# A change to a kernel

A Trainium2 kernel in raw Bass. Each change is traced through the code before it is run; then its result is given, and at the end why.

## The inputs

From the reference program:

~~~python
kernel_name = 'mk_conv_preact_d1_conv_nchw512_015b0d'
_drawn_inputs = setup_inputs
def setup_inputs(seed: int = 0):
    np.random.seed(seed)
    _w = jnp.asarray
    def _rec_inputs():
        import jax
        import jax.numpy as jnp
        _gk = jax.random.key(seed)
        x = -0.0001732 + 1 * jax.random.normal(jax.random.fold_in(_gk, 1), (4, 512, 48, 48), jnp.float32)
        return x
    x = _rec_inputs()
    def _L0_conv_setup():
        import jax, jax.numpy as jnp
        import numpy as np
        HEADS = 8
        key = jax.random.key(seed)
        ks = jax.random.split(key, 6)
        b, c, w, h = (4, 512, 48, 48)
        qc, vc = (512, 512)
        s = 1.0 / np.sqrt(c)
        return {'x': jax.random.normal(ks[0], (b, c, w, h), dtype=jnp.float32), 'Wq': jax.random.normal(ks[1], (qc, c), dtype=jnp.float32) * s, 'Wk': jax.random.normal(ks[2], (qc, c), dtype=jnp.float32) * s, 'Wv': jax.random.normal(ks[3], (vc, c), dtype=jnp.float32) * s, 'Wsc': jax.random.normal(ks[4], (vc, c), dtype=jnp.float32) * s, 'gamma': jax.random.normal(ks[5], (1, vc, 1, 1), dtype=jnp.float32)}
    _L0_conv_all = _L0_conv_setup()
    _L0_conv_in = {k: v for k, v in _L0_conv_all.items() if k in ('Wq', 'Wk', 'Wv', 'Wsc', 'gamma', )}
    del _L0_conv_all
    return {
        "x": x,
        "L0_conv_Wq": _L0_conv_in["Wq"],
        "L0_conv_Wk": _L0_conv_in["Wk"],
        "L0_conv_Wv": _L0_conv_in["Wv"],
        "L0_conv_Wsc": _L0_conv_in["Wsc"],
        "L0_conv_gamma": _L0_conv_in["gamma"],
    }
def setup_inputs(seed=0):
    import zlib
    import numpy as np
    out = dict(_drawn_inputs(seed))
    spreads = {}
    factors = {}
    for name, (base, spread) in spreads.items():
        noise = np.random.default_rng([zlib.crc32(name.encode()), seed]).standard_normal(out[name].shape)
        drawn = base * np.exp(spread * noise) if base else spread * noise
        out[name] = jnp.asarray(drawn.astype(out[name].dtype))
    for name, factor in factors.items():
        out[name] = (out[name] * factor).astype(out[name].dtype)
    return out
~~~

## The kernel

This version passes the check below. Parts that the changes do not touch are left out, as marked.

~~~python
from contextlib import ExitStack
import concourse.bass as bass
from concourse import mybir
F32 = mybir.dt.float32
F16 = mybir.dt.float16
BF16 = mybir.dt.bfloat16
ALU = mybir.AluOpType
ACT = mybir.ActivationFunctionType
AX = mybir.AxisListType
P = 128
BATCH, C, N = 4, 512, 48 * 48
HEADS = 8
D = C // HEADS
CT = C // P
BLOCKS = HEADS // 2
CH = 384
NCH = N // CH
QT = CH // P
MT = N // P
V1 = 2 * D + 1
# ... lines 21 to 27 stand in the diff
QS = 8.0
# ... lines 29 to 38 stand in the diff
        def sb(name, shape, dt):
            return ctx.enter_context(nc.sbuf_tensor(name, shape, dt))
        def sem(name):
            return ctx.enter_context(nc.semaphore(name))
        QK = sb("QK", [P, 2, 2, 4, N], F16)
        QH, KH, QB, KB = (QK[:, :, :, i, :] for i in range(4))
        V = sb("V", [P, MT, HEADS * V1], F16)
        xh = sb("xh", [P, CT, N], F16)
        xl = sb("xl", [P, CT, N], F16)
        WT = sb("WT", [P, 4, 2, CT, C], F16)
        PE32 = sb("PE32", [P, PB, PAIR], F32)
        PLO = sb("PLO", [P, PB, PAIR], F16)
        xr = sb("xr", [P, N], F32)
        gx = sb("gx", [P, CT, CH], F32)
        attn = sb("attn", [P, N], F32)
        Oe = sb("Oe", [P, 2, QT, V1], F32)
        gam = sb("gam", [P, C], F32)
        identf = sb("identf", [P, P], F32)
        identh = sb("identh", [P, P], F16)
# ... lines 58 to 61 left out
        c16 = sb("c16", [P, 4 * MT], F16)
        cT = sb("cT", [4 * MT, P], F16)
        rc = sb("rc", [P, 2, QT, 1], F32)
        stat = sb("stat", [P, CT, NCH * 6], F32)
        mv = sb("mv", [P, CT, 2], F32)
        gn = sb("gn", [P, 11, CT], F32)
        gn_mean, gn_dev, gn_sq, gn_var, gn_ve, gn_root, gn_r, gn_a, gn_b, gn_rstd, gn_bias = (
            gn[:, i, :] for i in range(11))
# ... lines 70 to 77 stand in the diff
        s_wld = sem("s_wld")
        s_gam = sem("s_gam")
        s_d = sem("s_d")
        s_hi = sem("s_hi")
        s_dfree = sem("s_dfree")
        s_score = sem("s_score")
        s_exp = sem("s_exp")
# ... lines 85 to 87 left out
        s_mx = sem("s_mx")
        s_mxf = sem("s_mxf")
        s_oe = sem("s_oe")
        s_rc = sem("s_rc")
        s_pool = sem("s_pool")
        s_post = sem("s_post")
        s_cc = sem("s_cc")
        s_ct = sem("s_ct")
# ... lines 96 to 101 stand in the diff
        s_gh = sem("s_gh")
        s_gno = sem("s_gno")
# ... lines 104 to 109 stand in the diff
        s_gs = sem("s_gs")
        s_ld = [sem(f"s_ld{i}") for i in range(3)]
        s_add = sem("s_add")
        s_st = [sem(f"s_st{i}") for i in range(3)]
        block = ctx.enter_context(nc.Block())
        class At:
# ... lines 116 to 122 stand in the diff
                self.gn = self.gn + b
                self.ring = self.ring + b * (BLOCKS + 4)
                self.qk = self.qk + b * BLOCKS
                self.mxblk = self.mxblk + b * BLOCKS
# ... lines 127 to 143 stand in the diff
                    inside = "" if last else ("", "stats", "norm", "")[j]
                    do.attend(at, b, j, following, inside)
# ... lines 146 to 150 left out
                    if inside == "stats":
                        do.root(at)
# ... lines 153 to 161 stand in the diff
                a = At()
                a.d, a.hi, a.blk, a.gs, a.gn = at.d, at.hi, at.blk, at.gs, at.gn
                a.ring, a.qk, a.mxblk = at.ring, at.qk, at.mxblk
                return a.goto_body(b)
# ... lines 166 to 171 stand in the diff
                chunk(c, False)
# ... lines 173 to 178 stand in the diff
                if inside == "norm":
                    at.gn += 1
        @block.sync
        def _(sp):
            class Do(Phases):
                def weights(self, at):
                    for i, w in enumerate((wq, wk, wv, wsc)):
                        dst = wnat[i // 2][:, (i % 2) * CT * C:(i % 2 + 1) * CT * C]
# ... lines 187 to 235 stand in the diff
                            for h in range(2):
                                hp = slice(h * D, (h + 1) * D)
                                for lane, to, parts in ((0, 0, slice(1, 3)),
                                                        (0, 2, slice(1, 4, 2)),
# ... lines 240 to 250 stand in the diff
                    sp.wait_ge(s_ct, at.mxblk)
                    for h in range(2):
                        for r in range(2):
# ... lines 254 to 263 stand in the diff
                        self.stats(at, b + 1)
                    if inside == "norm":
# ... lines 266 to 279 left out
        def _(pe):
            def claim(at, exps=True):
                if exps and not (isinstance(at.blk, int) and at.blk == 0):
                    pe.wait_ge(s_exp, exps_before(at))
                pe.wait_ge(s_dfree, at.d)
                pe.sem_inc(s_phase, 1)
            def three(dst, terms):
                n = 0
                for lhs, rhs in terms:
                    last = pe.matmul(dst, lhs, rhs, start=n == 0, stop=n == len(terms) - 1)
                    n += 1
                return last
            PARTS3 = [(0, 0), (0, 1), (1, 0)]
            xp = (xh, xl)
            class Do(Phases):
                def weights(self, at):
                    pe.wait_ge(s_const, 5)
                    pe.wait_ge(s_wld, 64)
                    for w in range(4):
                        wn = wnat[w // 2][:, (w % 2) * CT * C:(w % 2 + 1) * CT * C].rearrange(
                            "p (t c) -> p t c", t=CT)
                        for t in range(CT):
                            n = w * CT + t
                            if n >= 2:
                                pe.wait_ge(s_dfree, n - 1)
                            for o in range(CT):
                                last = pe.transpose(SL[n % 2][:, 0, o * P:(o + 1) * P],
                                                    wn[:, o, t * P:(t + 1) * P], identf[:, :])
# ... lines 308 to 314 stand in the diff
                    pe.wait_ge(s_gv, 3 * at.gs - 2)
                    pe.matmul(SL[0][:, 0, 0:CT], gmat[:, :], mv[:, :, 0], start=True, stop=True).then_inc(s_d, 1)
# ... lines 317 to 389 stand in the diff
                        pe.wait_ge(s_pack[u], PACK * (NCH // 2) * at.qk)
                    pe.wait_ge(s_crow, 64 * at.mxblk)
                    claim(at, exps=False)
                    def weigh(q, kk, first=False):
# ... lines 394 to 408 left out
                        last.then_inc(s_pfree, 1)
                    def chunk(c, first):
# ... lines 411 to 421 stand in the diff
                                                 QB[0:D + 2, par, h, bass.ds(c * CH, CH)],
                                                 start=False, stop=True)
                            last.then_inc(s_score, 1)
                            if k >= 2:
                                weigh(q, k - 2, first)
                            elif not first:
                                weigh(q - 1, MT + k - 2)
# ... lines 429 to 450 left out
        def _(act):
            class Do(Phases):
                def weights(self, at):
                    for n in range(U_W):
                        act.wait_ge(s_d, n + 1)
                        act.activation(WT[:, n // CT, 0, n % CT, :], SL[n % 2][:, 0, :], ACT.Copy,
# ... lines 457 to 463 stand in the diff
                    act.activation(gn_root, gn_ve, ACT.Sqrt).then_inc(s_gs, 1)
# ... lines 465 to 517 stand in the diff
                        act.activation(Oe[:, :, :, :],
                                       OB[:, :, 0:QT * OW].rearrange("p h (i x) -> p h i x", x=OW)[:, :, :, 0:V1],
                                       ACT.Copy).then_inc(s_oe, 1)
                    def chunk(c, first):
                        q = at.blk * NCH + c
                        for k in range(MT):
                            if k == 2 and not first:
                                evacuate(q - 1)
                            act.wait_ge(s_score, q * MT + k + 1)
                            if not (first and k < PB):
                                act.wait_ge(s_pfree, q * MT + k - PB + 1)
                            act.activation(PE32[:, k % PB, :].rearrange("p (h n) -> p h n", h=2),
                                           SL[k % 2][:, :, 0:CH], ACT.Exp, scale=1.0 / SS).then_inc(s_exp, 1)
                            if k == 6 and inside == "norm":
                                self.norm_piece(at.gn, c)
# ... lines 533 to 541 left out
        @block.vector
# ... lines 543 to 549 stand in the diff
                    for n in range(U_W):
                        dve.wait_ge(s_hi, n + 1)
                        nc.vector.scalar_tensor_tensor(
                            out=WT[:, n // CT, 1, n % CT, :], in0=SL[n % 2][:, 0, :], scalar=WS,
# ... lines 554 to 571 stand in the diff
                    def link(ins):
# ... lines 573 to 575 left out
                    dve.wait_ge(s_gst, NCH * at.gs)
# ... lines 577 to 594 left out
                    nc.vector.tensor_scalar(gn_bias, gn_b, -1.0, None, ALU.mult).then_inc(s_rstd, 1)
# ... lines 596 to 652 stand in the diff
                    nc.vector.tensor_scalar(c16[:, 0:2 * MT], cmx[:, :], -1.0 / ONE, None, ALU.mult).then_inc(s_cc, 1)
                    dve.wait_ge(s_cc, n + 2)
                    nc.vector.scalar_tensor_tensor(out=c16[:, 2 * MT:], in0=cmx[:, :], scalar=-1.0 / ONE,
# ... lines 656 to 668 stand in the diff
                        nc.vector.tensor_tensor(
                            PLO[:, k % PB, 0:SHARE], PE32[:, k % PB, 0:SHARE],
                            PE32[:, k % PB, 0:SHARE].bitcast(BF16)[:, 1:2 * SHARE:2],
                            ALU.subtract).then_inc(s_rest, 1)
                    def chunk(c, first):
# ... lines 674 to 680 stand in the diff
                                split(q - 1, MT - 1)
                            if k == 4 and not first:
                                invert(q - 1)
                            if k == 9 and inside == "stats":
                                self.stats_piece(at.gs, c)
# ... lines 686 to 706 left out
        def _(pool):
            class Do(Phases):
                def weights(self, at):
# ... lines 710 to 715 stand in the diff
                        nc.gpsimd.affine_select(out=m[:, :], in_=m[:, :], compare_op=ALU.not_equal, fill=1.0,
# ... lines 717 to 723 left out
                    nc.gpsimd.affine_select(out=g, in_=g, compare_op=ALU.is_ge, fill=0.0, base=GROUP - 1,
                                            pattern=[[GROUP, P // GROUP], [0, GROUP]], channel_multiplier=-1
# ... lines 726 to 732 stand in the diff
                def norm_piece(self, g, c):
                    pool.wait_ge(s_gh, NCH * g + c + 1)
# ... lines 735 to 760 stand in the diff
                        step = 4 + 2 * q
                        sums = Oe[:, :, :, 0:D]
                        pool.wait_ge(s_oe, q + 1)
                        nc.gpsimd.tensor_tensor(sums, sums, Oe[:, :, :, D:2 * D], ALU.add).then_inc(s_pool, 1)
# ... lines 765 to 774 left out
                    def chunk(c, first):
                        q = at.blk * NCH + c
                        for k in range(MT):
                            pool.wait_ge(s_exp, q * MT + k + 1)
                            nc.gpsimd.tensor_tensor(
                                PLO[:, k % PB, SHARE:], PE32[:, k % PB, SHARE:],
                                PE32[:, k % PB, SHARE:].bitcast(BF16)[:, 1:2 * (PAIR - SHARE):2],
                                ALU.subtract).then_inc(s_restp, 1)
                            if k == 8 and not first:
                                weigh_by(q - 1, c - 1)
                            if k == 14 and inside == "norm":
                                self.norm_piece(at.gn, c)
# ... lines 787 to 814 left out
~~~

## The check

Each version is built for the chip and then run in the instruction-level simulator with its race detector on. The run must end, and the outputs must be finite and agree with the reference within bounds. A version can fail by a data race, a semaphore race, a deadlock, NaN or inf, wrong values, a read of memory that it has not written, or a refusal by the build. The simulator fills memory that was never written with NaN and refuses most reads of bytes that still belong to an earlier tile.

## Change 1, to the kernel above

~~~diff
--- before.py
+++ after.py
@@ -21,7 +21,7 @@
 OW = V1 + 1
 PB = 3
 PAIR = 2 * CH
-PARTS = N // PAIR
+PARTS = N // CH
 GROUP = C // 32
 EPS = 1e-5
 WS = 64.0
@@ -29,10 +29,13 @@
 ONE = 256.0
 SS = QS * QS
 UNITS = NCH * MT
+TOPS = 2 * UNITS
 PACK = 6 * 16
-SHARE = 512
+SHARE = 384
 G4 = CT * CH
-U_W, U_GN, U_SC, U_V, U_QK, U_SHIFT, U_FIN = 4 * CT, 2, CT * 3, MT, NCH, 1, 3
+U_W, U_GN, U_SC, U_V, U_QK, U_FIN = 4 * CT, 2, CT * 3, MT, NCH, 3
+OPEN_TOPS = (range(0, 7), range(7, 14), range(14, 21), range(21, 29), range(29, 36))
+Q_PARTS = ((0, 1), (1, NCH // 2))
 def build(nc, x, wq, wk, wv, wsc, gamma, out):
     ctx = ExitStack()
     with ctx:
@@ -70,8 +73,9 @@
         SL = [ctx.enter_context(nc.psum_tensor(f"SL{i}", [P, 2, 512], F32)) for i in range(2)]
         MX = ctx.enter_context(nc.psum_tensor("MX", [P, 2, 512], F32))
         OB = ctx.enter_context(nc.psum_tensor("OB", [P, 2, 512], F32))
-        stage = PE32[:, :, :].rearrange("p a n -> p (a n)")[:, 0:2 * PAIR].bitcast(F16).rearrange(
+        stage = gx[:, :, :].rearrange("p t n -> p (t n)").bitcast(F16).rearrange(
             "p (s a n) -> p s a n", s=2, a=4)
+        gx3 = (gx[:, :, :], *(t[:, 0:G4].rearrange("p (t n) -> p t n", t=CT) for t in (xr, attn)))
         wnat = [t[:, :, :].rearrange("p t n -> p (t n)").bitcast(F32) for t in (xh, xl)]
         xrc = xr[:, :].rearrange("p (s n) -> p s n", s=3)
         s_const = sem("s_const")
@@ -96,6 +100,9 @@
         s_crow = sem("s_crow")
         s_pack = [sem(f"s_pack{i}") for i in range(2)]
         s_qk = sem("s_qk")
+        s_sh = sem("s_sh")
+        s_g0 = [sem(f"s_g0{i}") for i in range(3)]
+        s_gl = sem("s_gl")
         s_gx = sem("s_gx")
         s_gst = sem("s_gst")
         s_gt = sem("s_gt")
@@ -104,6 +111,7 @@
         s_rstd = sem("s_rstd")
         s_gv = sem("s_gv")
         s_mark = sem("s_mark")
+        s_spmark = sem("s_spmark")
         s_phase = sem("s_phase")
         s_gn0 = sem("s_gn0")
         s_gn = sem("s_gn")
@@ -116,7 +124,7 @@
             def __init__(self):
                 self.d = self.hi = self.blk = self.gs = self.gn = self.ring = self.qk = self.mxblk = 0
             def goto_body(self, b):
-                self.d = self.d + b * (U_GN + U_SC + U_V + BLOCKS * (U_QK + U_SHIFT + U_FIN))
+                self.d = self.d + b * (U_GN + U_SC + U_V + BLOCKS * (U_QK + U_FIN))
                 self.hi = self.hi + b * (U_V + BLOCKS * U_QK)
                 self.blk = self.blk + b * BLOCKS
                 self.gs = self.gs + b
@@ -127,17 +135,17 @@
                 return self
         def program(eng, do):
             at = At()
-            do.stats(at)
+            do.open_stats(at)
             do.weights(at)
             do.root(at)
-            do.norm(at)
-            do.shortcut(at, 0)
-            do.values(at)
-            do.qk(at, 0)
-            do.maxima(at)
+            do.open_norm(at)
+            do.qk(at, 0, 0)
+            do.qk(at, 0, 1)
+            do.opening(at)
             do.shift_parts(at)
-            do.qk(at, 1)
+            do.qk(at, 1, 0)
             do.shift(at, 0)
+            do.qk(at, 1, 1)
             def body(b, at, last):
                 for j in range(BLOCKS):
                     following = not last or j + 1 < BLOCKS
@@ -153,9 +161,11 @@
                     if j == BLOCKS - 1 and not last:
                         do.values(at)
                     if not last or j + 2 < BLOCKS:
-                        do.qk(at, (j + 2) % BLOCKS)
+                        do.qk(at, (j + 2) % BLOCKS, 0)
                     if following:
                         do.shift(at, (j + 1) % 2)
+                    if not last or j + 2 < BLOCKS:
+                        do.qk(at, (j + 2) % BLOCKS, 1)
                     if inside != "norm":
                         do.finish(at, b, j)
             def placed(b):
@@ -166,6 +176,13 @@
             with eng.Fori(0, BATCH - 1) as b:
                 body(b, placed(b), False)
             body(BATCH - 1, placed(BATCH - 1), True)
+        def pairs(eng, part, chunks):
+            lo, hi = Q_PARTS[part]
+            if hi - lo == 1:
+                chunks(lo, 0)
+            else:
+                with eng.Fori(lo, hi) as a:
+                    chunks(a, lo)
         def attend_chunks(eng, chunk):
             chunk(0, True)
             with eng.Fori(1, NCH) as c:
@@ -173,6 +190,16 @@
         def exps_before(at):
             return at.blk * UNITS
         class Phases:
+            def qk_done(self, at, part):
+                lo, hi = Q_PARTS[part]
+                at.d += 2 * (hi - lo)
+                at.hi += 2 * (hi - lo)
+                at.qk += part
+            def opened(self, at):
+                at.d += U_SC + U_V
+                at.hi += U_V
+                at.ring += CT
+                at.mxblk += 1
             def inside(self, at, inside):
                 if inside == "stats":
                     at.gs += 1
@@ -187,49 +214,74 @@
                         sp.dma_start(dst.rearrange("p (t c) -> p t c", t=CT),
                                      w.rearrange("(t p) c -> p t c", p=P)).then_inc(s_wld, 16)
                     sp.dma_start(gam[:, :], gamma.partition_broadcast(P)).then_inc(s_gam, 16)
-                def pieces(self, b, g, done, before):
-                    if not (isinstance(before[1], int) and before[1] == 0):
-                        sp.wait_ge(*before)
+                def pieces(self, b, done, before):
                     rows = x[bass.ds(b * C, C), :].rearrange("(t p) n -> p t n", p=P)
-                    def chunk(c, first):
-                        if not first:
-                            sp.wait_ge(done, NCH * g + c)
+                    with sp.Fori(0, NCH) as c:
+                        sp.wait_ge(done, before + c)
                         sp.dma_start(gx[:, :, :], rows[:, :, bass.ds(c * CH, CH)]).then_inc(s_gx, 16)
-                    attend_chunks(sp, chunk)
-                def stats(self, at, b=0):
-                    self.pieces(b, at.gs, s_gst, (s_gno, NCH * at.gs))
+                def open_stats(self, at):
+                    rows = x[0:C, :].rearrange("(t p) n -> p t n", p=P)
+                    for c in range(NCH):
+                        if c >= 3:
+                            sp.wait_ge(s_gst, c - 2)
+                        sp.dma_start(gx3[c % 3], rows[:, :, c * CH:(c + 1) * CH]).then_inc(s_g0[c % 3], 16)
                     at.gs += 1
+                def open_norm(self, at):
+                    rows = x[0:C, :].rearrange("(t p) n -> p t n", p=P)
+                    for c in range(NCH):
+                        if c < 3:
+                            sp.wait_ge(s_gst, NCH - 2 + c)
+                        else:
+                            sp.wait_ge(s_gl, c - 2)
+                        sp.dma_start(gx3[c % 3], rows[:, :, c * CH:(c + 1) * CH]).then_inc(s_g0[c % 3], 16)
+                    at.gn += 1
+                def stage_packed(self, at):
+                    for u in range(2):
+                        sp.wait_ge(s_pack[u], PACK * (NCH // 2) * at.qk)
+                    sp.sem_inc(s_spmark, 1)
+                def stats(self, at, b):
+                    self.stage_packed(at)
+                    self.pieces(b, s_gst, NCH * at.gs)
+                    at.gs += 1
+                def norm(self, at, b):
+                    self.stage_packed(at)
+                    self.pieces(b, s_gno, NCH * (at.gn - 1) + 1)
+                    at.gn += 1
                 def root(self, at):
                     at.d += U_GN
-                def norm(self, at, b=0):
-                    self.pieces(b, at.gn, s_gno, (s_gst, NCH * (at.gn + 1)))
-                    at.gn += 1
                 def piece(self, at, n):
                     if isinstance(at.ring, int) and at.ring + n // 3 == 0:
                         return
                     sp.wait_ge(s_st[n % 3], 16 * (at.ring + n // 3))
                 def shortcut(self, at, b):
+                    xv, ov = (t[bass.ds(b * C, C), :].rearrange("(a r p) n -> p a r n", p=P, r=2)
+                              for t in (x, out))
                     def load(n):
                         self.piece(at, n)
-                        sp.dma_start(xrc[:, n % 3, :], x[bass.ds(b * C + (n // 3) * P, P),
-                                     (n % 3) * PAIR:(n % 3 + 1) * PAIR]).then_inc(s_ld[n % 3], 16)
+                        sp.dma_start(xrc[:, n % 3, :].rearrange("p (r n) -> p r n", r=2),
+                                     xv[:, n % 2, :, n // 2 * CH:(n // 2 + 1) * CH]).then_inc(s_ld[n % 3], 16)
                     for n in range(3):
                         load(n)
                     for n in range(U_SC):
                         sp.wait_ge(s_add, 3 * at.ring + n + 1)
-                        sp.dma_start(out[bass.ds(b * C + (n // 3) * P, P),
-                                     (n % 3) * PAIR:(n % 3 + 1) * PAIR], xrc[:, n % 3, :]
+                        sp.dma_start(ov[:, n % 2, :, n // 2 * CH:(n // 2 + 1) * CH],
+                                     xrc[:, n % 3, :].rearrange("p (r n) -> p r n", r=2)
                                      ).then_inc(s_st[n % 3], 16)
                         if n + 3 < U_SC:
                             load(n + 3)
                     at.ring += CT
                     at.d += U_SC
+                def opening(self, at):
+                    ring = at.ring
+                    self.shortcut(at, 0)
+                    at.ring, at.d = ring, at.d - U_SC
+                    self.opened(at)
                 def values(self, at):
                     at.d += U_V
                     at.hi += U_V
-                def qk(self, at, j):
+                def qk(self, at, j, part):
                     par = j % 2
-                    with sp.Fori(0, NCH // 2) as a:
+                    def chunks(a, lo):
                         for u in range(2):
                             q0 = a * PAIR + u * CH
                             sp.wait_ge(s_qk, at.qk * NCH + a * 2 + u + 1)
@@ -240,11 +292,8 @@
                                                         (D, 0, slice(0, 3, 2))):
                                     sp.dma_start(QK[lane:lane + D, par, h, to:to + 2, bass.ds(q0, CH)],
                                                  stage[hp, u, parts, :]).then_inc(s_pack[u], 16)
-                    at.qk += 1
-                    at.d += U_QK
-                    at.hi += U_QK
-                def maxima(self, at):
-                    at.mxblk += 1
+                    pairs(sp, part, chunks)
+                    self.qk_done(at, part)
                 def shift_parts(self, at):
                     pass
                 def shift(self, at, par):
@@ -254,10 +303,10 @@
                             row = (2 * r + h) * MT
                             sp.dma_start(QB[D + r:D + r + 1, par, h, :].rearrange("o (a n) -> o a n", n=P),
                                          cT[row:row + MT, :]).then_inc(s_crow, 16)
-                    at.d += U_SHIFT
                 def attend(self, at, b, j, following, inside):
+                    for s in range(3):
+                        sp.wait_ge(s_st[s], 16 * at.ring)
                     for n in range(3):
-                        self.piece(at, n)
                         sp.dma_start(xrc[:, n, :], out[bass.ds(b * C + j * P, P), n * PAIR:(n + 1) * PAIR]
                                      ).then_inc(s_ld[n], 16)
                     if inside == "stats":
@@ -308,7 +357,7 @@
                             last.then_inc(s_d, 1)
                     at.d += U_W
                     at.hi += U_W
-                def stats(self, at):
+                def open_stats(self, at):
                     at.gs += 1
                 def root(self, at):
                     claim(at)
@@ -317,73 +366,79 @@
                     pe.wait_ge(s_gv, 3 * at.gs - 1)
                     pe.matmul(SL[1][:, 0, 0:CT], gmat[:, :], gn_var, start=True, stop=True).then_inc(s_d, 1)
                     at.d += U_GN
-                def norm(self, at):
+                def open_norm(self, at):
                     at.gn += 1
+                def sum_shortcut(self, at, d, c, n):
+                    pe.wait_ge(s_dfree, d - 1)
+                    for u in range(2):
+                        o0 = (2 * n + u) * P
+                        last = three(SL[n][:, u, 0:CH], [
+                            (WT[:, 3, wp, t, o0:o0 + P], xp[p][:, t, bass.ds(c * CH, CH)])
+                            for t in range(CT) for wp, p in PARTS3])
+                    last.then_inc(s_d, 1)
+                def sum_values(self, at, d, m, u):
+                    pe.wait_ge(s_dfree, d - 1)
+                    three(OB[:, u, :], [
+                        (xp[p][:, t, bass.ds(m * P, P)], WT[:, 2, wp, t, :])
+                        for t in range(CT) for wp, p in PARTS3]).then_inc(s_d, 1)
                 def shortcut(self, at, b):
-                    pe.wait_ge(s_gno, NCH * at.gn)
+                    pe.wait_ge(s_gno, NCH * (at.gn - 1) + 1)
                     claim(at)
-                    with pe.Fori(0, CT // 2) as a:
-                        for n in range(6):
-                            pe.wait_ge(s_dfree, at.d + a * 6 + n - 1)
-                            for u in range(2):
-                                q0 = (n % 3) * PAIR + u * CH
-                                last = three(SL[n % 2][:, u, 0:CH], [
-                                    (WT[:, 3, wp, t, bass.ds(a * 2 * P + (n // 3) * P, P)],
-                                     xp[p][:, t, q0:q0 + CH]) for t in range(CT) for wp, p in PARTS3])
-                            last.then_inc(s_d, 1)
+                    with pe.Fori(0, NCH) as c:
+                        for n in range(2):
+                            self.sum_shortcut(at, at.d + 2 * c + n, c, n)
                     at.ring += CT
                     at.d += U_SC
                 def values(self, at):
+                    pe.wait_ge(s_oe, NCH * at.blk)
                     claim(at)
                     with pe.Fori(0, MT // 2) as a:
                         for u in range(2):
-                            pe.wait_ge(s_dfree, at.d + a * 2 + u - 1)
-                            three(SL[u][:, 0, :], [
-                                (xp[p][:, t, bass.ds(a * 2 * P + u * P, P)], WT[:, 2, wp, t, :])
-                                for t in range(CT) for wp, p in PARTS3]).then_inc(s_d, 1)
+                            self.sum_values(at, at.d + a * 2 + u, a * 2 + u, u)
                     at.d += U_V
                     at.hi += U_V
-                def qk(self, at, j):
+                def opening(self, at):
+                    for u in range(2):
+                        pe.wait_ge(s_pack[u], PACK * (NCH // 2) * at.qk)
                     claim(at)
-                    with pe.Fori(0, NCH // 2) as a:
+                    def chunk(c, first):
+                        for n in range(5):
+                            for k in OPEN_TOPS[n]:
+                                self.top(0, c * 2 * MT, c, k, not (first and k < 2))
+                            if n < 3:
+                                self.sum_values(at, at.d + c * 5 + n, c * 3 + n, n % 2)
+                            else:
+                                self.sum_shortcut(at, at.d + c * 5 + n, c, n - 3)
+                    attend_chunks(pe, chunk)
+                    self.opened(at)
+                def qk(self, at, j, part):
+                    def chunks(a, lo):
                         for u in range(2):
-                            pe.wait_ge(s_dfree, at.d + a * 2 + u - 1)
+                            pe.wait_ge(s_dfree, at.d + (a - lo) * 2 + u - 1)
                             for w in range(2):
                                 last = three(SL[u][:, w, 0:CH], [
                                     (WT[:, w, wp, t, j * P:(j + 1) * P],
                                      xp[p][:, t, bass.ds(a * PAIR + u * CH, CH)])
                                     for t in range(CT) for wp, p in PARTS3])
                             last.then_inc(s_d, 1)
-                    at.qk += 1
-                    at.d += U_QK
-                    at.hi += U_QK
-                def top(self, dst, par, c, k):
+                    if part == 0:
+                        if isinstance(at.qk, int) and at.qk == 0:
+                            pe.wait_ge(s_gl, NCH)
+                        claim(at)
+                    pairs(pe, part, chunks)
+                    self.qk_done(at, part)
+                def top(self, par, n, c, k, wait=True):
                     i, h, t = k // (2 * PARTS), k // PARTS % 2, k % PARTS
-                    for u in range(2):
-                        k0 = t * PAIR + u * CH
-                        last = pe.matmul(dst[:, u, 0:CH], QH[:, par, h, bass.ds(c * CH + i * P, P)],
-                                         KH[:, par, h, k0:k0 + CH], start=True, stop=True)
-                    last.then_inc(s_mx, 1)
-                def maxima(self, at):
-                    for u in range(2):
-                        pe.wait_ge(s_pack[u], PACK * (NCH // 2) * at.qk)
-                    claim(at)
-                    def chunk(c, first):
-                        for k in range(MT):
-                            if not (first and k < 3):
-                                pe.wait_ge(s_mxf, c * MT + k - 2)
-                            self.top((MX, SL[0], SL[1])[k % 3], 0, c, k)
-                    attend_chunks(pe, chunk)
-                    pe.wait_ge(s_mxf, UNITS)
-                    at.mxblk += 1
+                    if wait:
+                        pe.wait_ge(s_mxf, n + k - 1)
+                    pe.matmul(MX[:, k % 2, 0:CH], QH[:, par, h, bass.ds(c * CH + i * P, P)],
+                              KH[:, par, h, t * CH:(t + 1) * CH], start=True, stop=True).then_inc(s_mx, 1)
                 def shift_parts(self, at):
                     pass
                 def shift(self, at, par):
-                    claim(at)
                     pe.wait_ge(s_cc, 3 * at.mxblk)
-                    pe.transpose(SL[0][0:4 * MT, 0, :].bitcast(F16)[:, 0:P], c16[:, :], identh[:, :]
-                                 ).then_inc(s_d, 1)
-                    at.d += U_SHIFT
+                    pe.transpose(MX[0:4 * MT, 0, :].bitcast(F16)[:, 0:P], c16[:, :], identh[:, :]
+                                 ).then_inc(s_sh, 1)
                 def attend(self, at, b, j, following, inside):
                     par = j % 2
                     for u in range(2):
@@ -411,11 +466,12 @@
                         q = at.blk * NCH + c
                         for k in range(MT):
                             if following:
-                                pe.wait_ge(s_mxf, (at.mxblk * NCH + c) * MT + k)
-                                self.top(MX, 1 - par, c, k)
+                                self.top(1 - par, (at.mxblk * NCH + c) * 2 * MT, c, 2 * k)
                             if not (first and k < 2):
                                 pe.wait_ge(s_exp, q * MT + k - 1)
                             for h in range(2):
+                                if following and h:
+                                    self.top(1 - par, (at.mxblk * NCH + c) * 2 * MT, c, 2 * k + 1)
                                 pe.matmul(SL[k % 2][:, h, 0:CH], KH[:, par, h, k * P:(k + 1) * P],
                                           QH[:, par, h, bass.ds(c * CH, CH)], start=True, stop=False)
                                 last = pe.matmul(SL[k % 2][:, h, 0:CH], KB[0:D + 2, par, h, k * P:(k + 1) * P],
@@ -457,7 +513,7 @@
                                        scale=WS).then_inc(s_hi, 1)
                     at.d += U_W
                     at.hi += U_W
-                def stats(self, at):
+                def open_stats(self, at):
                     at.gs += 1
                 def root(self, at):
                     act.wait_ge(s_gv, 3 * at.gs)
@@ -465,53 +521,57 @@
                     at.d += U_GN
                 def norm_piece(self, g, c):
                     act.wait_ge(s_rstd, g + 1)
-                    act.wait_ge(s_gx, 16 * (NCH * (2 * g + 1) + c + 1))
+                    act.wait_ge(s_gx, 16 * (NCH * (2 * g - 1) + c + 1))
                     for t in range(CT):
                         last = act.activation(gx[:, t, :], gx[:, t, :], ACT.Identity,
                                               bias=gn_bias[:, t:t + 1], scale=gn_rstd[:, t:t + 1])
                     last.then_inc(s_gt, 1)
                     act.wait_ge(s_gt, NCH * g + c + 1)
                     act.activation(xh[:, :, bass.ds(c * CH, CH)], gx[:, :, :], ACT.Copy).then_inc(s_gh, 1)
-                def norm(self, at):
-                    with act.Fori(0, NCH) as c:
-                        self.norm_piece(at.gn, c)
+                def open_norm(self, at):
+                    for c in range(NCH):
+                        act.wait_ge(s_gt, c + 1)
+                        act.activation(xh[:, :, c * CH:(c + 1) * CH], gx3[c % 3], ACT.Copy).then_inc(s_gh, 1)
                     at.gn += 1
                 def shortcut(self, at, b):
                     at.ring += CT
                     at.d += U_SC
+                def take_values(self, d, m, u):
+                    act.wait_ge(s_d, d + 1)
+                    vv = V[:, bass.ds(m, 1), :].rearrange("p a (h x) -> p (a h) x", x=V1)
+                    act.activation(vv[:, :, D:2 * D], OB[:, u, :].rearrange("p (h d) -> p h d", d=D),
+                                   ACT.Copy, scale=QS / WS).then_inc(s_hi, 1)
                 def values(self, at):
                     with act.Fori(0, MT // 2) as a:
                         for u in range(2):
-                            act.wait_ge(s_d, at.d + a * 2 + u + 1)
-                            vv = V[:, bass.ds(a * 2 + u, 1), :].rearrange("p a (h x) -> p (a h) x", x=V1)
-                            act.activation(vv[:, :, D:2 * D],
-                                           SL[u][:, 0, :].rearrange("p (h d) -> p h d", d=D),
-                                           ACT.Copy, scale=QS / WS).then_inc(s_hi, 1)
+                            self.take_values(at.d + a * 2 + u, a * 2 + u, u)
                     at.d += U_V
                     at.hi += U_V
-                def qk(self, at, j):
-                    def chunks(a):
+                def opening(self, at):
+                    with act.Fori(0, NCH) as c:
+                        for n in range(3):
+                            self.take_values(at.d + c * 5 + n, c * 3 + n, n % 2)
+                    self.opened(at)
+                def qk(self, at, j, part):
+                    def chunks(a, lo):
                         for u in range(2):
-                            act.wait_ge(s_d, at.d + a * 2 + u + 1)
+                            act.wait_ge(s_d, at.d + (a - lo) * 2 + u + 1)
                             if not (isinstance(a, int) and isinstance(at.qk, int) and a + at.qk == 0):
                                 act.wait_ge(s_pack[u], PACK * (NCH // 2 * at.qk + a))
                             act.activation(stage[:, u, 1:3, :], SL[u][:, :, 0:CH],
                                            ACT.Copy, scale=QS / WS).then_inc(s_hi, 1)
-                    chunks(0)
-                    with act.Fori(1, NCH // 2) as a:
-                        chunks(a)
-                    at.qk += 1
-                    at.d += U_QK
-                    at.hi += U_QK
-                def maxima(self, at):
-                    at.mxblk += 1
+                    if part == 0 and isinstance(at.qk, int) and at.qk == 0:
+                        act.wait_ge(s_gl, NCH)
+                    if part == 0 and not isinstance(at.qk, int):
+                        act.wait_ge(s_gno, NCH * (at.gn - 1) + 1)
+                        act.wait_ge(s_gst, NCH * at.gs)
+                    pairs(act, part, chunks)
+                    self.qk_done(at, part)
                 def shift_parts(self, at):
                     pass
                 def shift(self, at, par):
-                    at.d += U_SHIFT
+                    pass
                 def attend(self, at, b, j, following, inside):
-                    for u in range(2):
-                        act.wait_ge(s_pack[u], PACK * (NCH // 2) * at.qk)
                     def evacuate(q):
                         act.wait_ge(s_pfree, (q + 1) * MT)
                         act.wait_ge(s_post, q + 1)
@@ -543,7 +603,6 @@
         def _(dve):
             class Do(Phases):
                 def weights(self, at):
-                    nc.vector.memset(gn[:, :, :], 0.0).then_inc(s_gn0, 1)
                     nc.vector.memset(QK[D:D + 2, :, :, 3, :], ONE).then_inc(s_const, 1)
                     nc.vector.memset(V[:, :, :].rearrange("p a (h x) -> p (a h) x", x=V1)[:, :, 2 * D:V1],
                                      1.0).then_inc(s_const, 1)
@@ -554,18 +613,22 @@
                             in1=WT[:, n // CT, 0, n % CT, :], op0=ALU.mult, op1=ALU.subtract
                             ).then_inc(s_dfree, 1)
                     dve.wait_ge(s_gam, 16)
-                    dve.wait_ge(s_gn0, 1)
                     nc.vector.tensor_scalar(gam[:, :], gam[:, :], 1.0 / QS, None, ALU.mult).then_inc(s_const, 1)
                     at.d += U_W
                     at.hi += U_W
                 def stats_piece(self, g, c):
-                    dve.wait_ge(s_gx, 16 * (2 * NCH * g + c + 1))
+                    dve.wait_ge(s_gx, 16 * (2 * NCH * (g - 1) + c + 1))
                     for t in range(CT):
                         last = nc.vector.bn_stats(stat[:, t, bass.ds(c * 6, 6)], gx[:, t, :])
                     last.then_inc(s_gst, 1)
-                def stats(self, at):
-                    with dve.Fori(0, NCH) as c:
-                        self.stats_piece(at.gs, c)
+                def open_stats(self, at):
+                    nc.vector.memset(gn[:, :, :], 0.0).then_inc(s_gn0, 1)
+                    for c in range(NCH):
+                        dve.wait_ge(s_g0[c % 3], 16 * (c // 3 + 1))
+                        for t in range(CT):
+                            last = nc.vector.bn_stats(stat[:, t, c * 6:c * 6 + 6], gx3[c % 3][:, t, :])
+                        last.then_inc(s_gst, 1)
+                    dve.wait_ge(s_gn0, 1)
                     at.gs += 1
                 def root(self, at):
                     steps = [(at.gs - 1) * 9]
@@ -596,57 +659,81 @@
                     dve.wait_ge(s_rstd, at.gs)
                     dve.sem_inc(s_dfree, 2)
                     at.d += U_GN
-                def norm(self, at):
+                def open_norm(self, at):
+                    def scale(c):
+                        dve.wait_ge(s_g0[c % 3], 16 * (2 + c // 3 + 1))
+                        for t in range(CT):
+                            last = nc.vector.tensor_scalar(
+                                gx3[c % 3][:, t, :], gx3[c % 3][:, t, :], gn_mean[:, t:t + 1],
+                                gn_rstd[:, t:t + 1], ALU.subtract, ALU.mult)
+                        last.then_inc(s_gt, 1)
+                    scale(0)
+                    for c in range(NCH):
+                        if c + 1 < NCH:
+                            scale(c + 1)
+                        dve.wait_ge(s_gh, c + 1)
+                        nc.vector.tensor_tensor(xl[:, :, c * CH:(c + 1) * CH], gx3[c % 3],
+                                                xh[:, :, c * CH:(c + 1) * CH], ALU.subtract).then_inc(s_gl, 1)
                     at.gn += 1
+                def add_shortcut(self, d, ring, a, n):
+                    dve.wait_ge(s_ld[n % 3], 16 * (ring + a * 2 + n // 3 + 1))
+                    dve.wait_ge(s_d, d + 1)
+                    piece = xrc[:, n % 3, :].rearrange("p (u n) -> p u n", u=2)
+                    nc.vector.scalar_tensor_tensor(
+                        out=piece, in0=SL[n % 2][:, :, 0:CH], scalar=1.0 / WS, in1=piece,
+                        op0=ALU.mult, op1=ALU.add).then_inc(s_add, 1)
+                    dve.wait_ge(s_add, 3 * ring + a * 6 + n + 1)
+                    dve.sem_inc(s_dfree, 1)
+                def rest_values(self, hi, m, u):
+                    dve.wait_ge(s_hi, hi + 1)
+                    vv = V[:, bass.ds(m, 1), :].rearrange("p a (h x) -> p (a h) x", x=V1)
+                    nc.vector.scalar_tensor_tensor(
+                        out=vv[:, :, 0:D], in0=OB[:, u, :].rearrange("p (h d) -> p h d", d=D),
+                        scalar=QS / WS, in1=vv[:, :, D:2 * D], op0=ALU.mult, op1=ALU.subtract
+                        ).then_inc(s_dfree, 1)
                 def shortcut(self, at, b):
-                    with dve.Fori(0, CT // 2) as a:
+                    with dve.Fori(0, 2) as a:
                         for n in range(6):
-                            dve.wait_ge(s_ld[n % 3], 16 * (at.ring + a * 2 + n // 3 + 1))
-                            dve.wait_ge(s_d, at.d + a * 6 + n + 1)
-                            piece = xrc[:, n % 3, :].rearrange("p (u n) -> p u n", u=2)
-                            nc.vector.scalar_tensor_tensor(
-                                out=piece, in0=SL[n % 2][:, :, 0:CH], scalar=1.0 / WS, in1=piece,
-                                op0=ALU.mult, op1=ALU.add).then_inc(s_add, 1)
-                            dve.wait_ge(s_add, 3 * at.ring + a * 6 + n + 1)
-                            dve.sem_inc(s_dfree, 1)
+                            self.add_shortcut(at.d + a * 6 + n, at.ring, a, n)
                     at.ring += CT
                     at.d += U_SC
                 def values(self, at):
                     with dve.Fori(0, MT // 2) as a:
                         for u in range(2):
-                            dve.wait_ge(s_hi, at.hi + a * 2 + u + 1)
-                            vv = V[:, bass.ds(a * 2 + u, 1), :].rearrange("p a (h x) -> p (a h) x", x=V1)
-                            nc.vector.scalar_tensor_tensor(
-                                out=vv[:, :, 0:D], in0=SL[u][:, 0, :].rearrange("p (h d) -> p h d", d=D),
-                                scalar=QS / WS, in1=vv[:, :, D:2 * D], op0=ALU.mult, op1=ALU.subtract
-                                ).then_inc(s_dfree, 1)
+                            self.rest_values(at.hi + a * 2 + u, a * 2 + u, u)
                     at.d += U_V
                     at.hi += U_V
-                def qk(self, at, j):
-                    with dve.Fori(0, NCH // 2) as a:
+                def opening(self, at):
+                    with dve.Fori(0, 2) as a:
+                        for e in range(3):
+                            c = a * 3 + e
+                            for n in range(5):
+                                for k in OPEN_TOPS[n]:
+                                    self.top(c * 2 * MT, c, k)
+                                if n < 3:
+                                    self.rest_values(at.hi + c * 3 + n, c * 3 + n, n % 2)
+                                else:
+                                    self.add_shortcut(at.d + c * 5 + n, at.ring, a, 2 * e + n - 3)
+                    self.opened(at)
+                def qk(self, at, j, part):
+                    def chunks(a, lo):
                         for u in range(2):
-                            dve.wait_ge(s_hi, at.hi + a * 2 + u + 1)
+                            dve.wait_ge(s_hi, at.hi + (a - lo) * 2 + u + 1)
                             nc.vector.scalar_tensor_tensor(
                                 out=stage[:, u, 0:4:3, :], in0=SL[u][:, :, 0:CH], scalar=QS / WS,
                                 in1=stage[:, u, 1:3, :], op0=ALU.mult, op1=ALU.subtract).then_inc(s_qk, 1)
                             dve.wait_ge(s_qk, at.qk * NCH + a * 2 + u + 1)
                             dve.sem_inc(s_dfree, 1)
-                    at.qk += 1
-                    at.d += U_QK
-                    at.hi += U_QK
-                def top(self, src, n, c, k):
+                    pairs(dve, part, chunks)
+                    self.qk_done(at, part)
+                def top(self, n, c, k):
                     i, h, t = k // (2 * PARTS), k // PARTS % 2, k % PARTS
                     dve.wait_ge(s_mx, n + k + 1)
                     nc.vector.tensor_reduce(mx3[:, h, bass.ds(c * QT * PARTS + i * PARTS + t, 1)],
-                                            src[:, :, 0:CH], AX.XY, ALU.max).then_inc(s_mxf, 1)
-                def maxima(self, at):
-                    with dve.Fori(0, NCH) as c:
-                        for k in range(MT):
-                            self.top((MX, SL[0], SL[1])[k % 3], c * MT, c, k)
-                    at.mxblk += 1
+                                            MX[:, k % 2, 0:CH], AX.X, ALU.max).then_inc(s_mxf, 1)
                 def shift_parts(self, at):
                     n = 3 * (at.mxblk - 1)
-                    dve.wait_ge(s_mxf, at.mxblk * UNITS)
+                    dve.wait_ge(s_mxf, at.mxblk * TOPS)
                     nc.vector.tensor_reduce(cmx[:, :], mx3[:, :, :].rearrange("p h (m t) -> p (h m) t", t=PARTS),
                                             AX.X, ALU.max).then_inc(s_cc, 1)
                     dve.wait_ge(s_cc, n + 1)
@@ -656,13 +743,10 @@
                                                    in1=c16[:, 0:2 * MT], op0=ALU.mult, op1=ALU.subtract
                                                    ).then_inc(s_cc, 1)
                 def shift(self, at, par):
-                    dve.wait_ge(s_d, at.d + 1)
+                    dve.wait_ge(s_sh, at.mxblk)
                     if not (isinstance(at.mxblk, int) and at.mxblk == 1):
                         dve.wait_ge(s_crow, 64 * (at.mxblk - 1))
-                    nc.vector.tensor_copy(cT[:, :], SL[0][0:4 * MT, 0, :].bitcast(F16)[:, 0:P]).then_inc(s_ct, 1)
-                    dve.wait_ge(s_ct, at.mxblk)
-                    dve.sem_inc(s_dfree, 1)
-                    at.d += U_SHIFT
+                    nc.vector.tensor_copy(cT[:, :], MX[0:4 * MT, 0, :].bitcast(F16)[:, 0:P]).then_inc(s_ct, 1)
                 def attend(self, at, b, j, following, inside):
                     def split(q, k):
                         dve.wait_ge(s_exp, q * MT + k + 1)
@@ -674,7 +758,8 @@
                         q = at.blk * NCH + c
                         for k in range(MT):
                             if following:
-                                self.top(MX, (at.mxblk * NCH + c) * MT, c, k)
+                                self.top((at.mxblk * NCH + c) * 2 * MT, c, 2 * k)
+                                self.top((at.mxblk * NCH + c) * 2 * MT, c, 2 * k + 1)
                             if k:
                                 split(q, k - 1)
                             elif not first:
@@ -710,6 +795,7 @@
                     nc.gpsimd.memset(identf[:, :], 0.0).then_inc(s_pool, 1)
                     nc.gpsimd.memset(identh[:, :], 0.0).then_inc(s_pool, 1)
                     nc.gpsimd.memset(rc[:, :, :, :], 0.0).then_inc(s_post, 1)
+                    nc.gpsimd.memset(Oe[:, :, :, :], 0.0).then_inc(s_gno, 1)
                     nc.gpsimd.memset(gmat[:, :], 1.0 / GROUP).then_inc(s_pool, 1)
                     pool.wait_ge(s_pool, 3)
                     for m in (identf, identh):
@@ -726,7 +812,7 @@
                                             ).then_inc(s_const, 1)
                     at.d += U_W
                     at.hi += U_W
-                def stats(self, at):
+                def open_stats(self, at):
                     at.gs += 1
                 def root(self, at):
                     at.d += U_GN
@@ -735,26 +821,22 @@
                     pool.sem_inc(s_mark, 1)
                     nc.gpsimd.tensor_tensor(xl[:, :, bass.ds(c * CH, CH)], gx[:, :, :],
                                             xh[:, :, bass.ds(c * CH, CH)], ALU.subtract).then_inc(s_gno, 1)
-                def norm(self, at):
-                    with pool.Fori(0, NCH) as c:
-                        self.norm_piece(at.gn, c)
+                def open_norm(self, at):
                     at.gn += 1
+                def opening(self, at):
+                    self.opened(at)
                 def shortcut(self, at, b):
                     at.ring += CT
                     at.d += U_SC
                 def values(self, at):
                     at.d += U_V
                     at.hi += U_V
-                def qk(self, at, j):
-                    at.qk += 1
-                    at.d += U_QK
-                    at.hi += U_QK
-                def maxima(self, at):
-                    at.mxblk += 1
+                def qk(self, at, j, part):
+                    self.qk_done(at, part)
                 def shift_parts(self, at):
                     pass
                 def shift(self, at, par):
-                    at.d += U_SHIFT
+                    pass
                 def attend(self, at, b, j, following, inside):
                     pool.wait_ge(s_d, at.d)
                     def weigh_by(q, c):
~~~

### Trace

1. The diff, hunk by hunk.
- Constants: PARTS 3→6, TOPS=216, SHARE 512→384, U_SHIFT gone, OPEN_TOPS and Q_PARTS new.
- Buffers: `stage` moves from PE32 to `gx`; `gx3` spans gx, xr and attn.
- Semaphores: s_sh, s_g0[3], s_gl, s_spmark.
- Program: open_stats, open_norm, a fused `opening`, and `qk` in two parts around `shift`.
- SP: ring loads, `stage_packed`, shortcut as row pair by column chunk, all-s_st wait in attend.
- PE: values into OB, one-bank tops into MX, shift into MX with s_sh.
- ACT, DVE, Pool: counterparts; DVE makes the opening xl; Pool clears Oe with an s_gno increment.

2. Sizes. N=2304, CH=384, NCH=6, MT=18. gx is 1536 F32 = 3072 F16 = 2·4·384, so `stage` fits. G4=1536 fits in xr and attn (2304 each). SBUF bytes: QK 73728, V 37152, xh+xl 36864, WT 32768, PE32 9216, PLO 4608, xr 9216, gx 6144, attn 9216, Oe 3096, gam 2048, identities 768, c16+cT 400, rc 24, stat 576, mv 32, gn 176: 226032. The lines for gmat, mx3 and cmx are left out. With gmat 512, cmx 144 and mx3 at 2·108·4=864 the sum would be 227552, under the 229376 bytes (224 KiB) the Trainium skill's SBUF page gives as active, before the DMA-descriptor scratch is taken off. That mx3 scales with PARTS is not printed; the rearrange `"p h (m t)"` with t=PARTS is consistent with it. Some doubt remains.

3. Opening statistics. DMA c=3 into slot 0 waits `s_gst, c - 2` = 1, so piece 0 is read. DVE waits s_g0[c%3] for 16, then 32. In open_norm c=0,1,2 wait s_gst 4,5,6: pieces 3,4,5 are read. c=3 waits s_gl≥1. DVE `16 * (2 + c // 3 + 1)` gives 48 and 64. Only one load per slot is in flight, so counts do not mix.

4. Does scale/xl order close? DVE runs scale(0), scale(1), wait s_gh≥1, xl(0), scale(2), and so on. scale(3) needs a DMA that needs s_gl≥1, already issued by xl(0). ACT waits s_gt≥c+1 before reading, and s_gh returns to DVE, which also covers the DVE read of its own scaled slot. The scalars follow `dve.wait_ge(s_rstd, at.gs)`. xh and xl hold wnat until the transposes end; the norm depends on PE's root matmuls after those.

5. Later counts. s_gt and s_gh stand at 6, so norm_piece with g=1 expects 7 onward. s_gx starts at 0: stats g=1 waits 16(c+1), norm waits 16(6+c+1), stats g=2 waits 16(12+c+1). s_gno starts at 1 from the Oe clear; SP norm waits 1+c and shortcut waits 7 with at.gn=2. These agree.

6. Does norm's first gx load wait for the last statistics read? SP no longer names s_gst there. After the j=1 attend, ACT's qk part 0 waits `s_gst, NCH * at.gs` = 12 before writing stage; the packs follow, and SP waits `PACK * (NCH // 2) * at.qk` before norm. The order is transitive. Conversely, after norm ACT waits s_gno = 7, so stage writes follow Pool's reads. In the last body at.qk is an int and the waits vanish, but there is no inside work there and body 2's j=2 qk waited already. In the opening `act.wait_ge(s_gl, NCH)` protects gx.

7. qk split. Part 0 makes 2 units, part 1 makes 4: at.d and at.hi grow by 6 = U_QK, at.qk by 1. s_qk targets qk·6+a·2+u+1 run 1..6. Part 1 has no claim; its first wait s_dfree≥at.d−1 frees SL[0], and shift now uses MX, not SL. ACT stage waits are PACK·(3qk+a), with six DMAs per u matching PACK=96.

8. Opening on PE. Units per chunk: OB0, OB1, OB0, SL0, SL1. Unit 2 waits dfree≥at.d+1 (unit 0 free); next chunk's unit 5 waits ≥at.d+4 (unit 2 free). DVE counts: c=a·3+e, hi+3c+n+1, and shortcut index 2e+n−3 gives 0..5, SL parity equal to PE's n−3. For c=4: a=1, e=1, indices 2 and 3, s_add targets 9 and 10. SP's twelve pieces use chunk n//2 and row pair n%2; PE's o0=(2n+u)·P matches rearrange `(a r p)`.

9. Tops. 36 per chunk, i=k//12, h=k//6%2, t=k%6; mx index reaches 107. PE waits `s_mxf, n + k - 1`, freeing MX[k%2] of top k−2; 36 is even, so parity carries on. Writes and DVE reads are in different banks. Can this deadlock in attend? PE top 2k+1 comes after s_exp≥q·18+k−1, meaning exp k−2. That exp needs weigh k−5, whose split DVE did at iteration k−4. DVE runs tops 2k, 2k+1 then split k−1, and PE's weigh k−2 needs split k−2 from iteration k−1. No cycle. In the opening both engines keep the same order and PE is at most two tops ahead while DVE does a value unit whose matmul was already issued.

10. Shift. PE waits s_cc≥3·mxblk, after `s_mxf, at.mxblk * TOPS`, so MX is read out. DVE waits s_sh≥mxblk. The next top in MX[0] follows PE's s_crow wait, which follows s_ct. c16 is rewritten only after DVE has passed s_sh. Removing U_SHIFT matches in goto_body and all engines, and s_d is no longer incremented there.

11. OB in values. The previous attend's output must leave first: `pe.wait_ge(s_oe, NCH * at.blk)`. Where at.blk advances and the last evacuate sits is left out; claim's use of exps_before(at) after attend fits an advance inside it. First attend's OB write follows the claim on s_dfree.

12. Shortcut order in DRAM. Attend reloads rows in another tiling than the stores. Three waits `s_st[s], 16 * at.ring` precede every load; ring=4 gives 64 per slot and 12 pieces give 4 stores each. xr as gx3[1] is idle by then, since SP passed s_qk, which DVE posts after s_gl work.

13. Pool's Oe clear versus ACT's first Oe write: s_post≥1 comes from the earlier rc memset. Does anything order the clear? Each Q7 core works in order, and gmat's memset follows it; s_pool≥3 leads to s_const, PE and then ACT. SHARE=384 gives Pool PLO 384:768, equal widths on both operands. PE's waits on the halves are left out.

14. Weighing. No printed count or ordering fails. The riskiest new access is the gx/stage alias at norm's first load; ACT's `act.wait_ge(s_gst, NCH * at.gs)` followed by `stage_packed` closes it. Residual risk lies in mx3's unseen size, tight SBUF and the unseen evacuate placement. The forecast is a pass.

Verdict before the run: it passes the check (chance of passing: 82 in 100).

### Result

The version passed the check.

## Why change 1 passed

A near version failed with a data race:

~~~text
PsumBankConflict: PSUM bank conflict (core 0): Activation READ(OB) and the earlier PE WRITE(OB) both use PSUM bank 6, partitions 0-31, and nothing orders them: the earlier instruction is PE instruction #9634 and engine Activation is only synchronized with PE instructions through #9630.
Prior Instruction I-7991 :  PE Matmult out=[dt.float32@OB_set:[[1024, 128], [1, 512]]] in=[dt.float16@WT_set+8704:[[16384, 128], [1, 512]], dt.float16@xh_set:R[PE_tmp_7989][[9216, 128], [1, 128]]] start_tensor_calc=False stop_tensor_calc=False tile_size=(128, 128) tile_position=(0, 0) 
[cut]
~~~

From that version to this one:

~~~diff
--- before.py
+++ after.py
@@ -391,4 +391,5 @@
                     at.d += U_SC
                 def values(self, at):
+                    pe.wait_ge(s_oe, NCH * at.blk)
                     claim(at)
                     with pe.Fori(0, MT // 2) as a:
~~~

The change moves the value matmuls from `SL` into `OB`, the buffer from which ACT copies each attend's weighted sums into `Oe`. The passing version keeps the two apart with `pe.wait_ge(s_oe, NCH * at.blk)` ahead of `claim(at)` in `values`. That copy carries `.then_inc(s_oe, 1)`, one per chunk, so `NCH * at.blk` means that every finished block's `OB` has been read.

The near version lacks only that line. Its message names a PE Matmult writing `OB` from `xh_set` and `WT_set`, which is `sum_values`, and an Activation read of `OB` in bank 6 that nothing orders. `claim` waits for `s_exp` and `s_dfree`; neither is raised by ACT's copy out of `OB`. Before the change the value matmuls wrote `SL[u]`, so `claim` did not have to cover `OB`.

The rule is in the message and in the Trainium skill's PSUM page: two engines on one bank and quadrant need an order, and on the chip a collision is an error with wrong data. In `opening` no attend has run, so `OB` holds no sums to be read.

The trace in hindsight. The forecast was right. Step 11 decided it, quoting the `s_oe` wait, though step 14 ranked the `gx`/`stage` alias as riskier.

Step 6 holds. `goto_body` adds `b * BLOCKS` and b is `BATCH - 1` = 3 in the last body, so `at.qk` is an int there and the ACT guard `not isinstance(at.qk, int)` drops both waits. The last loads into `gx` are those of body 2's "norm", which runs in the j=2 attend, and the `qk` part 0 after that attend has already waited for `s_gno` and `s_gst`.

Steps 2, 11 and 13 rested on left-out lines; the pass settles the space doubt.

To carry over. When matmuls are moved into a PSUM buffer that another engine drains, check for a wait on the semaphore raised by that drain, since waits written for the old buffer may not cover it.
